# A change to a kernel

A Trainium2 kernel in Tile for eight cores. Each change is traced through the code before it is run; then its result is given, and at the end why.

## The inputs

From the reference program:

~~~python
kernel_name = 'mk_seq_postln_d1_jaxref_r8_fe4c9a'
~~~

The reference program's inputs, by name, type and shape, before any split over the cores:

~~~text
L0_attn_X: bfloat16 [32, 256, 128]
L0_attn_Wq: bfloat16 [2, 8, 128, 16]
L0_attn_Wk: bfloat16 [2, 8, 128, 16]
L0_attn_Wv: bfloat16 [2, 8, 128, 16]
L0_attn_W_G: bfloat16 [2, 128, 128]
L0_attn_W_O: bfloat16 [2, 128, 128]
L0_attn_gn_w: bfloat16 [2, 128]
L0_attn_gn_b: bfloat16 [2, 128]
L0_attn_ln1_w: bfloat16 [2, 128]
L0_attn_ln1_b: bfloat16 [2, 128]
L0_attn_ln2_w: bfloat16 [2, 128]
L0_attn_ln2_b: bfloat16 [2, 128]
L0_attn_ffn_w1: bfloat16 [2, 128, 512]
L0_attn_ffn_b1: bfloat16 [2, 512]
L0_attn_ffn_w2: bfloat16 [2, 512, 128]
L0_attn_ffn_b2: bfloat16 [2, 128]
L0_ffn_ln_g: bfloat16 [128]
L0_ffn_ln_b: bfloat16 [128]
L0_ffn_wq: bfloat16 [128, 128]
L0_ffn_wk: bfloat16 [128, 128]
L0_ffn_wv: bfloat16 [128, 128]
L0_ffn_wo: bfloat16 [128, 128]
L0_ffn_gate_w: bfloat16 [8, 128]
L0_ffn_w1: bfloat16 [8, 128, 512]
L0_ffn_b1: bfloat16 [8, 512]
L0_ffn_w2: bfloat16 [8, 512, 128]
L0_ffn_b2: bfloat16 [8, 128]
~~~

## The kernel

This version passes the check below.

~~~python
import numpy as np
import ml_dtypes
import concourse.bass as bass
from concourse import mybir
F32 = mybir.dt.float32
BF16 = mybir.dt.bfloat16
I32 = mybir.dt.int32
OP = mybir.AluOpType
AF = mybir.ActivationFunctionType
X = mybir.AxisListType.X
EPS = 1e-5
D = 128
L = 256
HEADS = 8
HD = 16
def input_shard_spec():
    c8 = ("core_a", "core_b", "hbm")
    c4 = ("core_b", "hbm")
    return {
        "L0_attn_X": (c8, None, None),
        "L0_ffn_w1": (c4, None, None),
        "L0_ffn_b1": (c4, None),
        "L0_ffn_w2": (c4, None, None),
        "L0_ffn_b2": (c4, None),
    }
def _tables():
    half = HD // 2
    pos = np.arange(L, dtype=np.float64)
    base = (np.arange(0, HD, 2, dtype=np.float64) + 0.4 * HD) / (1.4 * HD)
    sc = base[None, :] ** (pos / 512.0)[:, None]
    inv = 1.0 / 10000.0 ** (np.arange(half, dtype=np.float64) / half)
    ang = pos[:, None] * inv[None, :]
    gam = (1.0 - np.exp(np.linspace(np.log(1 / 32), np.log(1 / 64), HEADS))).astype(np.float32)
    lg = np.log(gam.astype(np.float64))
    sgn = np.tile(np.array([-1.0, 1.0]), half)
    dup = lambda t: np.repeat(t, 2, axis=-1)
    out = []
    for s, g in ((sc, 1.0), (1.0 / sc, -1.0)):
        c = dup(np.cos(ang) * s)
        n = dup(np.sin(ang) * s) * sgn[None, :]
        dec = np.exp(g * lg[:, None] * (pos - 128.0)[None, :])
        for t in (c, n):
            full = dec[:, :, None] * t[None, :, :]
            out.append(full.transpose(0, 2, 1).reshape(D, L))
    return np.stack(out, axis=1)
def _constants():
    tab = _tables()
    p = np.arange(128)
    ident = np.eye(128)
    caus = (p[None, :] >= p[:, None]).astype(np.float64)
    blk = (p[None, :] // HD == p[:, None] // HD).astype(np.float64)
    ones32 = np.zeros((128, 8, 32))
    for j in range(8):
        ones32[:, j, 4 * j : 4 * j + 4] = 1.0
    bf = np.concatenate(
        [tab.reshape(128, -1), ident, caus, blk, ones32.reshape(128, -1)], axis=1
    ).astype(ml_dtypes.bfloat16)
    m2 = np.stack([(p // HD) % 2 == 0, (p // HD) % 2 == 1], axis=1)
    m8 = np.stack([(p // 4) % 8 == j for j in range(8)], axis=1)
    f = np.concatenate([m2, m8], axis=1).astype(np.float32)
    return bf, f
def kernel(tc, ins, outs):
    nc = tc.nc
    V, S, P, T = nc.vector, nc.scalar, nc.gpsimd, nc.tensor
    cb_np, cf_np = _constants()
    cb_d = nc.inline_tensor(cb_np, name="kconst_bf")
    cf_d = nc.inline_tensor(cf_np, name="kconst_f32")
    groups = [[0], [1], [2, 3]]
    with (
        tc.sbuf_pool(name="const", bufs=1) as cp,
        tc.sbuf_pool(name="work", bufs=2) as wp,
        tc.sbuf_pool(name="keep", bufs=1) as kp,
        tc.sbuf_pool(name="expp", bufs=4) as ep,
        tc.psum_pool(name="psA", bufs=2) as pa,
        tc.psum_pool(name="psB", bufs=4) as pb,
    ):
        x0 = cp.tile([128, 8, 128], BF16, name="x0")
        xd = ins["L0_attn_X"][:, :, :].rearrange("b (t p) d -> p (b t) d", p=128)
        for g in groups:
            a, b = g[0] * 2, g[-1] * 2 + 2
            nc.sync.dma_start(out=x0[:, a:b, :], in_=xd[:, a:b, :])
        cb = cp.tile([128, cb_np.shape[1]], BF16, name="cb")
        nc.scalar.dma_start(out=cb[:], in_=cb_d[:, :])
        cf = cp.tile([128, cf_np.shape[1]], F32, name="cf")
        nc.scalar.dma_start(out=cf[:], in_=cf_d[:, :])
        tabs = [cb[:, 256 * i : 256 * i + 256] for i in range(4)]
        ident = cb[:, 1024:1152]
        caus = cb[:, 1152:1280]
        blk = cb[:, 1280:1408]
        ones32 = cb[:, 1408:1664].rearrange("p (j c) -> p j c", j=8)
        m2 = cf[:, 0:2]
        m8 = cf[:, 2:10]
        def load(name, src, shape, dt=BF16, eng=None):
            t = cp.tile(shape, dt, name=name)
            (eng or nc.sync).dma_start(out=t[:], in_=src)
            return t
        def colvec(name, src, eng=None):
            raw = load(name + "_r", src.rearrange("l d -> d l"), [128, src.shape[0]], eng=eng)
            return raw
        hw = {}
        for n in ("Wq", "Wk", "Wv"):
            t = cp.tile([128, 2, 128], BF16, name=n)
            for l in range(2):
                nc.gpsimd.dma_start(
                    out=t[:, l, :].rearrange("d (h e) -> d h e", h=HEADS),
                    in_=ins["L0_attn_" + n][l, :, :, :].rearrange("h d e -> d h e"),
                )
            hw[n] = t
        WG = load("WG", ins["L0_attn_W_G"][:, :, :].rearrange("l d e -> d l e"), [128, 2, 128])
        WO = load("WO", ins["L0_attn_W_O"][:, :, :].rearrange("l d e -> d l e"), [128, 2, 128])
        vecs_src = ["gn_w", "gn_b", "ln1_w", "ln1_b", "ln2_w", "ln2_b"]
        vraw = cp.tile([128, 6, 2], BF16, name="vraw")
        for i, n in enumerate(vecs_src):
            nc.scalar.dma_start(out=vraw[:, i, :], in_=ins["L0_attn_" + n][:, :].rearrange("l d -> d l"))
        vf = cp.tile([128, 6, 2], F32, name="vf")
        P.tensor_copy(out=vf[:], in_=vraw[:])
        gnw, gnb, l1w, l1b, l2w, l2b = (
            [vf[:, i, l : l + 1] for l in range(2)] for i in range(6)
        )
        W1 = load("W1", ins["L0_attn_ffn_w1"][:, :, :].rearrange("l d f -> d l f"), [128, 2, 512])
        W2 = load("W2", ins["L0_attn_ffn_w2"][:, :, :].rearrange("l (k p) d -> p l k d", p=128), [128, 2, 4, 128])
        b1r = load("b1r", ins["L0_attn_ffn_b1"][:, :].rearrange("l (k p) -> p l k", p=128), [128, 2, 4])
        b1 = cp.tile([128, 2, 4], F32, name="b1")
        P.tensor_copy(out=b1[:], in_=b1r[:])
        b2 = load("b2", ins["L0_attn_ffn_b2"][:, :].partition_broadcast(128), [128, 2, 128])
        lgr = cp.tile([128, 2], BF16, name="lgr")
        nc.sync.dma_start(out=lgr[:, 0:1], in_=ins["L0_ffn_ln_g"][:].unsqueeze(1))
        nc.sync.dma_start(out=lgr[:, 1:2], in_=ins["L0_ffn_ln_b"][:].unsqueeze(1))
        lg = cp.tile([128, 2], F32, name="lg")
        P.tensor_copy(out=lg[:], in_=lgr[:])
        fw = {n: load(n, ins["L0_ffn_" + n][:, :], [128, 128]) for n in ("wq", "wk", "wv", "wo")}
        E1 = load("E1", ins["L0_ffn_w1"][:, :, :].rearrange("l d f -> d l f"), [128, 2, 512])
        E2 = load("E2", ins["L0_ffn_w2"][:, :, :].rearrange("l (k p) d -> p l k d", p=128), [128, 2, 4, 128])
        e1r = load("e1r", ins["L0_ffn_b1"][:, :].rearrange("l (k p) -> p l k", p=128), [128, 2, 4])
        e1 = cp.tile([128, 2, 4], F32, name="e1")
        P.tensor_copy(out=e1[:], in_=e1r[:])
        e2 = load("e2", ins["L0_ffn_b2"][:, :].partition_broadcast(128), [128, 2, 128])
        hs = {}
        for n in ("Wq", "Wk"):
            t = cp.tile([128, 2, 128], BF16, name=n + "s")
            src = hw[n][:].rearrange("d l (a two) -> d l a two", two=2)
            dst = t[:].rearrange("d l (a two) -> d l a two", two=2)
            for l in range(2):
                P.tensor_copy(out=dst[:, l, :, 0], in_=src[:, l, :, 1])
                P.tensor_copy(out=dst[:, l, :, 1], in_=src[:, l, :, 0])
            hs[n] = t
        WvC = cp.tile([128, 2, 128], BF16, name="WvC")
        vm = cp.tile([128, 16], F32, name="vm")
        for l in range(2):
            V.tensor_reduce(
                out=vm[:, 8 * l : 8 * l + 8],
                in_=hw["Wv"][:, l, :].rearrange("d (h e) -> d h e", h=8), axis=X, op=OP.add,
            )
            V.scalar_tensor_tensor(
                out=WvC[:, l, :].rearrange("d (h e) -> d h e", h=8),
                in0=vm[:, 8 * l : 8 * l + 8].unsqueeze(2).to_broadcast([128, 8, 16]),
                scalar=-1.0 / HD,
                in1=hw["Wv"][:, l, :].rearrange("d (h e) -> d h e", h=8),
                op0=OP.mult, op1=OP.add,
            )
        WOh = cp.tile([128, 2, 128], BF16, name="WOh")
        WOb = cp.tile([128, 2, 128], BF16, name="WOb")
        P.tensor_scalar(out=WOh[:], in0=WO[:], scalar1=0.5, scalar2=1.0, op0=OP.mult, op1=OP.mult)
        for l in range(2):
            P.tensor_scalar(out=WOb[:, l, :], in0=WO[:, l, :], scalar1=gnb[l], scalar2=0.5, op0=OP.mult, op1=OP.mult)
        wqh = cp.tile([128, 128], BF16, name="wqh")
        P.tensor_scalar(out=wqh[:], in0=fw["wq"][:], scalar1=0.5, scalar2=1.0, op0=OP.mult, op1=OP.mult)
        vexp = []
        for gi, g in enumerate(groups):
            t = kp.tile([128, 2 * len(g), 4, 8, 32], BF16, name=f"vexp{gi}")
            P.memset(t[:].rearrange("p a b c d -> p (a b c d)").bitcast(I32), 0)
            vexp.append(t)
        def rsqrt_into(y, v, n, tag, eps=EPS, scale=1.0):
            ve = wp.tile([128, 64], F32, tag="rs_ve", name="rs_ve")[:, 0:n]
            V.tensor_scalar(out=ve, in0=v, scalar1=scale, scalar2=eps, op0=OP.mult, op1=OP.add)
            yi = wp.tile([128, 64], F32, tag="rs_y0", name="rs_y0")[:, 0:n]
            V.tensor_scalar(
                out=yi.bitcast(I32), in0=ve.bitcast(I32), scalar1=-0.5, scalar2=float(0x5F3759DF),
                op0=OP.mult, op1=OP.add,
            )
            for it in range(2):
                a = wp.tile([128, 64], F32, tag="rs_a", name="rs_a")[:, 0:n]
                V.scalar_tensor_tensor(out=a, in0=yi, scalar=-0.5, in1=yi, op0=OP.mult, op1=OP.mult)
                V.tensor_tensor(out=a, in0=a, in1=ve, op=OP.mult)
                yo = y if it == 1 else wp.tile([128, 64], F32, tag="rs_y1", name="rs_y1")[:, 0:n]
                V.scalar_tensor_tensor(out=yo, in0=a, scalar=1.5, in1=yi, op0=OP.add, op1=OP.mult)
                yi = yo
        def ln_stats(src, nt):
            st = wp.tile([128, 4, 6], F32, tag="bst", name="bst")
            mv = wp.tile([128, 4, 2], F32, tag="bmv", name="bmv")
            for t in range(nt):
                V.bn_stats(out=st[:, t, :], in_=src[:, t, :])
                V.bn_aggr(out=mv[:, t, :], in_=st[:, t, :])
            return mv
        def ln_norm(dst, src, mv, r, nt):
            for t in range(nt):
                V.tensor_scalar(
                    out=dst[:, t, :], in0=src[:, t, :], scalar1=mv[:, t, 0:1], scalar2=r[:, t : t + 1],
                    op0=OP.subtract, op1=OP.mult,
                )
        def transp(src, nt):
            ps = pb.tile([128, 512], F32, tag="B", name="psT")
            v = ps[:].bitcast(BF16)[:, 0 : nt * 128]
            for t in range(nt):
                T.transpose(v[:, t * 128 : t * 128 + 128], src[:, t, :], ident)
            return v
        def layernorm_T(src, nt, w, b, tag):
            mv = ln_stats(src, nt)
            r = wp.tile([128, 4], F32, tag="lnr", name="lnr")
            rsqrt_into(r[:, 0:nt], mv[:, 0:nt, 1], nt, tag)
            xn = wp.tile([128, 4, 128], BF16, tag="xn", name="xn")
            ln_norm(xn, src, mv, r, nt)
            ps = transp(xn, nt)
            hT = wp.tile([128, 512], BF16, tag="hT", name="hT")[:, 0 : nt * 128]
            V.tensor_scalar(out=hT, in0=ps, scalar1=w, scalar2=b, op0=OP.mult, op1=OP.add)
            return hT
        def psB():
            return pb.tile([128, 512], F32, tag="B", name="psB")
        def psA():
            return pa.tile([128, 2, 512], F32, tag="A", name="psA")
        def ffn(hT, nt, w1, bias, w2, b2t, resid):
            N = nt * 128
            gt = wp.tile([128, 4, 512], BF16, tag="gelu", name="gelu")
            for hf in range(2):
                ps = psA()
                for k in range(2):
                    T.matmul(ps[:, k, 0:N], lhsT=w1[:, (2 * hf + k) * 128 : (2 * hf + k) * 128 + 128], rhs=hT, start=True, stop=True)
                for k in range(2):
                    kk = 2 * hf + k
                    S.activation(gt[:, kk, 0:N], ps[:, k, 0:N], AF.Gelu, bias=bias[:, kk : kk + 1], scale=1.0)
            ps = psB()
            o = ps[:, 0:N]
            o3 = o.rearrange("p (t d) -> p t d", d=128)
            for i, rr in enumerate(resid):
                T.matmul(o3, lhsT=ident, rhs=rr, start=(i == 0), stop=False, skip_group_check=True)
            T.matmul(o3, lhsT=ident, rhs=b2t.unsqueeze(1).to_broadcast([128, nt, 128]), start=False, stop=False, skip_group_check=True)
            for t in range(nt):
                for k in range(4):
                    T.matmul(
                        o[:, t * 128 : t * 128 + 128], lhsT=gt[:, k, t * 128 : t * 128 + 128], rhs=w2[:, k, :],
                        start=False, stop=(k == 3), skip_group_check=True,
                    )
            return o3
        def retention(l, xin, g, gi):
            nb = len(g)
            nt = 2 * nb
            N = nt * 128
            hT = layernorm_T(xin, nt, l1w[l], l1b[l], "ln1")
            qk = []
            for n, (tcs, tsn) in (("Wq", tabs[0:2]), ("Wk", tabs[2:4])):
                pc, pr = psB(), psB()
                T.matmul(pc[:, 0:N], lhsT=hw[n][:, l, :], rhs=hT, start=True, stop=True)
                T.matmul(pr[:, 0:N], lhsT=hs[n][:, l, :], rhs=hT, start=True, stop=True)
                a = wp.tile([128, 512], BF16, tag="rotA", name="rotA")[:, 0:N]
                b = wp.tile([128, 512], BF16, tag="rotB", name="rotB")[:, 0:N]
                v3 = lambda t: t.rearrange("p (b n) -> p b n", n=L)
                bc = lambda t: t.unsqueeze(1).to_broadcast([128, nb, L])
                V.tensor_tensor(out=v3(a), in0=v3(pc[:, 0:N]), in1=bc(tcs), op=OP.mult)
                V.tensor_tensor(out=v3(b), in0=v3(pr[:, 0:N]), in1=bc(tsn), op=OP.mult)
                q = wp.tile([128, 512], BF16, tag="rot" + n, name="rot" + n)[:, 0:N]
                V.tensor_tensor(out=q, in0=a, in1=b, op=OP.add)
                qk.append(q)
            q, k = qk
            pg = psB()
            T.matmul(pg[:, 0:N], lhsT=WG[:, l, :], rhs=hT, start=True, stop=True)
            th = wp.tile([128, 512], BF16, tag="th", name="th")[:, 0:N]
            S.activation(th, pg[:, 0:N], AF.Tanh, scale=0.5)
            g2 = wp.tile([128, 512], BF16, tag="g2", name="g2")[:, 0:N]
            V.scalar_tensor_tensor(out=g2, in0=th, scalar=1.0, in1=pg[:, 0:N], op0=OP.add, op1=OP.mult)
            pv = psB()
            for t in range(nt):
                T.matmul(pv[:, t * 128 : t * 128 + 128], lhsT=hT[:, t * 128 : t * 128 + 128], rhs=WvC[:, l, :], start=True, stop=True)
            v = wp.tile([128, 4, 128], BF16, tag="v", name="v")
            S.activation(v[:, 0:nt, :], pv[:, 0:N].rearrange("p (t d) -> p t d", d=128), AF.Copy)
            kE = wp.tile([128, 2, 512], BF16, tag="kE", name="kE")
            for i in range(2):
                P.tensor_scalar(out=kE[:, i, 0:N], in0=k, scalar1=m2[:, i : i + 1], scalar2=1.0, op0=OP.mult, op1=OP.mult)
            pk = psB()[:].bitcast(BF16)
            for b in range(nb):
                T.transpose(pk[:, b * 128 : b * 128 + 128], k[:, b * L : b * L + 128], ident)
            kt = wp.tile([128, 2, 128], BF16, tag="kt", name="kt")
            S.activation(kt[:, 0:nb, :], pk[:, 0 : nb * 128].rearrange("p (t d) -> p t d", d=128), AF.Copy)
            pst = psB()
            for b in range(nb):
                T.matmul(pst[:, b * 128 : b * 128 + 128], lhsT=kt[:, b, :], rhs=v[:, 2 * b, :], start=True, stop=True)
            st = wp.tile([128, 2, 128], BF16, tag="st", name="st")
            V.tensor_tensor(
                out=st[:, 0:nb, :], in0=pst[:, 0 : nb * 128].rearrange("p (t d) -> p t d", d=128),
                in1=blk.unsqueeze(1).to_broadcast([128, nb, 128]), op=OP.mult,
            )
            py = psB()
            y4 = py[:, 0:N]
            for b in range(nb):
                pm = []
                for gp in range(2):
                    ps = psA()
                    for c in range(2):
                        for va in range(2):
                            for gg in range(2):
                                r0 = 32 * (2 * gp + gg)
                                tok = b * L + c * 128
                                T.matmul(
                                    ps[:, gg, (2 * c + va) * 128 : (2 * c + va) * 128 + 128],
                                    lhsT=kE[r0 : r0 + 32, va, tok : tok + 128], rhs=q[r0 : r0 + 32, tok : tok + 128],
                                    start=True, stop=True,
                                )
                    m = wp.tile([128, 8, 128], BF16, tag="pm", name="pm", bufs=4)
                    V.tensor_tensor(
                        out=m[:], in0=ps[:].rearrange("p a (c n) -> p (a c) n", n=128),
                        in1=caus.unsqueeze(1).to_broadcast([128, 8, 128]), op=OP.mult,
                    )
                    pm.append(m)
                for c in range(2):
                    t = 2 * b + c
                    if c == 1:
                        T.matmul(y4[:, t * 128 : t * 128 + 128], lhsT=q[:, t * 128 : t * 128 + 128], rhs=st[:, b, :], start=True, stop=False, skip_group_check=True)
                    for h in range(8):
                        m = pm[h // 4]
                        sl = ((h // 2) % 2) * 4 + 2 * c + h % 2
                        T.matmul(
                            y4[:, t * 128 + 16 * h : t * 128 + 16 * h + 16], lhsT=m[:, sl, :], rhs=v[:, t, 16 * h : 16 * h + 16],
                            start=(c == 0), stop=True, skip_group_check=True,
                        )
            sq = wp.tile([128, 512], F32, tag="sq", name="sq")[:, 0:N]
            S.activation(sq, y4, AF.Square)
            ss = wp.tile([128, 32], F32, tag="ss", name="ss")[:, 0 : nt * 8]
            V.tensor_reduce(out=ss, in_=sq.rearrange("p (a e) -> p a e", e=16), axis=X, op=OP.add)
            rg = wp.tile([128, 32], F32, tag="rg", name="rg")[:, 0 : nt * 8]
            rsqrt_into(rg, ss, nt * 8, "gn", scale=1.0 / HD)
            z = wp.tile([128, 4, 128], BF16, tag="z", name="z")
            V.tensor_tensor(
                out=z[:, 0:nt, :].rearrange("p t (h e) -> p (t h) e", e=16),
                in0=y4.rearrange("p (a e) -> p a e", e=16), in1=rg.unsqueeze(2).to_broadcast([128, nt * 8, 16]), op=OP.mult,
            )
            pz = transp(z, nt)
            u = wp.tile([128, 512], BF16, tag="u", name="u")[:, 0:N]
            V.scalar_tensor_tensor(out=u, in0=pz, scalar=gnw[l], in1=g2, op0=OP.mult, op1=OP.mult)
            po = psB()
            o3 = po[:, 0:N].rearrange("p (t d) -> p t d", d=128)
            T.matmul(o3, lhsT=ident, rhs=xin[:, 0:nt, :], start=True, stop=False, skip_group_check=True)
            for t in range(nt):
                s = slice(t * 128, t * 128 + 128)
                T.matmul(po[:, s], lhsT=g2[:, s], rhs=WOb[:, l, :], start=False, stop=False, skip_group_check=True)
                T.matmul(po[:, s], lhsT=u[:, s], rhs=WOh[:, l, :], start=False, stop=True, skip_group_check=True)
            x1 = wp.tile([128, 4, 128], BF16, tag="x1", name="x1")
            S.activation(x1[:, 0:nt, :], o3, AF.Copy)
            h2 = layernorm_T(x1, nt, l2w[l], l2b[l], "ln2")
            resid = [x1[:, 0:nt, :]]
            if l == 1:
                a = g[0] * 2
                resid.append(x0[:, a : a + nt, :])
            return ffn(h2, nt, W1[:, l, :], b1[:, l, :], W2[:, l, :, :], b2[:, l, :], resid)
        def softmax_attn(z3, g, gi):
            nb = len(g)
            nt = 2 * nb
            N = nt * 128
            mv = ln_stats(z3, nt)
            r1 = wp.tile([128, 4], F32, tag="lnr", name="lnr")
            rsqrt_into(r1[:, 0:nt], mv[:, 0:nt, 1], nt, "m1")
            xm = kp.tile([128, nt, 128], BF16, name=f"xm{gi}")
            ln_norm(xm, z3, mv, r1, nt)
            v2 = wp.tile([128, 4], F32, tag="v2", name="v2")
            V.tensor_tensor(out=v2[:, 0:nt], in0=r1[:, 0:nt], in1=r1[:, 0:nt], op=OP.mult)
            V.tensor_tensor(out=v2[:, 0:nt], in0=v2[:, 0:nt], in1=mv[:, 0:nt, 1], op=OP.mult)
            r2 = wp.tile([128, 4], F32, tag="lnr2", name="lnr2")
            rsqrt_into(r2[:, 0:nt], v2[:, 0:nt], nt, "m2")
            xn = wp.tile([128, 4, 128], BF16, tag="xn", name="xn")
            for t in range(nt):
                V.tensor_scalar(out=xn[:, t, :], in0=xm[:, t, :], scalar1=r2[:, t : t + 1], scalar2=None, op0=OP.mult)
            ps = transp(xn, nt)
            xT = wp.tile([128, 512], BF16, tag="hT", name="hT")[:, 0:N]
            V.tensor_scalar(out=xT, in0=ps, scalar1=lg[:, 0:1], scalar2=lg[:, 1:2], op0=OP.mult, op1=OP.add)
            pq = psB()
            T.matmul(pq[:, 0:N], lhsT=wqh[:], rhs=xT, start=True, stop=True)
            q = kp.tile([128, N], BF16, name=f"q{gi}")
            V.tensor_copy(out=q[:], in_=pq[:, 0:N])
            pk = psB()
            T.matmul(pk[:, 0:N], lhsT=fw["wk"][:], rhs=xT, start=True, stop=True)
            k = kp.tile([128, N], BF16, name=f"k{gi}")
            V.tensor_copy(out=k[:], in_=pk[:, 0:N])
            kx = kp.tile([128, 8, N], BF16, name=f"kx{gi}")
            for j in range(8):
                eng = V if j % 2 == 0 else P
                eng.tensor_scalar(out=kx[:, j, :], in0=k[:], scalar1=m8[:, j : j + 1], scalar2=1.0, op0=OP.mult, op1=OP.mult)
            pv = psB()
            for t in range(nt):
                T.matmul(pv[:, t * 128 : t * 128 + 128], lhsT=xT[:, t * 128 : t * 128 + 128], rhs=fw["wv"][:], start=True, stop=True)
            for t in range(nt):
                dst = vexp[gi][:, t, :, :, :].rearrange("p c j d -> p c (j d)")
                dst = bass.AP(dst.tensor, dst.offset, [list(dst.ap[0]), [256, 4], [36, 8], [1, 4]])
                V.tensor_copy(out=dst, in_=pv[:, t * 128 : t * 128 + 128].rearrange("p (c j d) -> p c j d", c=4, j=8))
            oT = kp.tile([128, N], BF16, name=f"oT{gi}")
            for b in range(nb):
                acc = psB()
                qs = slice(b * L, b * L + L)
                for j in range(8):
                    pts = []
                    for rp in range(2):
                        ps = psA()
                        for kb in range(2):
                            for rr in range(2):
                                r0 = 32 * (2 * rp + rr)
                                T.matmul(
                                    ps[:, rr, kb * L : kb * L + L],
                                    lhsT=kx[r0 : r0 + 32, j, b * L + kb * 128 : b * L + kb * 128 + 128],
                                    rhs=q[r0 : r0 + 32, qs], start=True, stop=True,
                                )
                        pt = ep.tile([128, 2, 512], BF16, tag="pt", name="pt")
                        S.activation(pt[:], ps[:], AF.Exp)
                        pts.append(pt)
                    for kb in range(2):
                        for r in range(4):
                            rhs = pts[r // 2][:, r % 2, kb * L : kb * L + L]
                            first = j == 0 and kb == 0
                            last = j == 7 and kb == 1
                            T.matmul(
                                acc[32 * r : 32 * r + 32, 0:L], lhsT=vexp[gi][:, 2 * b + kb, r, j, :], rhs=rhs,
                                start=first, stop=last, skip_group_check=True, tile_position=(0, 32 * r),
                            )
                        for r in range(4):
                            rhs = pts[r // 2][:, r % 2, kb * L : kb * L + L]
                            T.matmul(
                                acc[32 * r : 32 * r + 32, L : 2 * L], lhsT=ones32[:, j, :], rhs=rhs,
                                start=False, stop=last, skip_group_check=True, tile_position=(0, 32 * r),
                            )
                rc = wp.tile([128, 256], F32, tag="rc", name="rc")
                V.reciprocal(out=rc[:], in_=acc[:, L : 2 * L])
                V.tensor_tensor(out=oT[:, qs], in0=acc[:, 0:L], in1=rc[:], op=OP.mult)
            return xm, oT
        def moe(xm, oT, g, gi):
            nb = len(g)
            nt = 2 * nb
            N = nt * 128
            e = g[0] // 2
            ps = psB()
            T.matmul(ps[:, 0:N], lhsT=fw["wo"][:], rhs=oT[:], start=True, stop=False, skip_group_check=True)
            for t in range(nt):
                T.matmul(ps[:, t * 128 : t * 128 + 128], lhsT=xm[:, t, :], rhs=ident, start=False, stop=True, skip_group_check=True)
            xf = wp.tile([128, 512], BF16, tag="xf", name="xf")[:, 0:N]
            V.tensor_copy(out=xf, in_=ps[:, 0:N])
            z3 = ffn(xf, nt, E1[:, e, :], e1[:, e, :], E2[:, e, :, :], e2[:, e, :], [xm[:, :, :]])
            mv = ln_stats(z3, nt)
            r = wp.tile([128, 4], F32, tag="lnr", name="lnr")
            rsqrt_into(r[:, 0:nt], mv[:, 0:nt, 1], nt, "f")
            y = kp.tile([128, nt, 128], BF16, name=f"y{gi}")
            ln_norm(y, z3, mv, r, nt)
            return y
        od = outs[0][:, :, :].rearrange("(r b) (t p) d -> p r (b t) d", r=8, p=128)
        zs = []
        for gi, g in enumerate(groups):
            nt = 2 * len(g)
            a = g[0] * 2
            o3 = retention(0, x0[:, a : a + nt, :], g, gi)
            x2 = wp.tile([128, 4, 128], BF16, tag="x2", name="x2")
            S.activation(x2[:, 0:nt, :], o3, AF.Copy)
            o3 = retention(1, x2, g, gi)
            xm, oT = softmax_attn(o3, g, gi)
            zs.append((xm, oT))
        for gi, g in enumerate(groups):
            nt = 2 * len(g)
            y = moe(zs[gi][0], zs[gi][1], g, gi)
            ev = kp.tile([128, 8, nt * 128], BF16, name=f"ev{gi}")
            with tc.collective(replica_groups=[list(range(8))], shared_outs=[ev[:]], sems=1) as cc:
                (recv,) = cc.sems
                inc = cc.remote_dma_broadcast_einops(
                    ev[:], y[:].rearrange("p t d -> p (t d)"), remote_sem=recv, repeat="R p f -> S p R f"
                )
                cc.wait_inc(recv, inc, acquire=[ev[:]])
            a = g[0] * 2
            for t in range(nt):
                (nc.sync if t % 2 == 0 else nc.scalar).dma_start(
                    out=od[:, :, a + t, :], in_=ev[:, :, t * 128 : t * 128 + 128]
                )
~~~

## The check

Each version is built for the chip and then run in the instruction-level simulator with its race detector on. The run must end, and the outputs must be finite and agree with the reference within bounds. A version can fail by a data race, a semaphore race, a deadlock, NaN or inf, wrong values, a read of memory that it has not written, or a refusal by the build. The simulator fills memory that was never written with NaN and refuses most reads of bytes that still belong to an earlier tile. Tile gives a tile its slot at its first write; tiles of one tag take their slots in the order in which the code first writes them, while other ready work may be reordered; a deadlock over slots is found when the kernel is built. The race detector takes semaphore waits and drains, with what follows from them, as order. Queue order serves between TensorE's matmuls and transposes, except in the row-tile case below; on another engine it does not order a compute instruction's write after an earlier compute instruction's read, whatever the distance. It also counts as data races, when nothing orders them, two engines on one PSUM bank and 32-partition quadrant, reads included; two matmuls from different row tiles of one tiling mode into one bank and quadrant; and two Pool instructions in which different Q7 cores both read or both write the same 16 partitions, the cores being counted from each operand's start partition. A wait on an engine's compute instruction covers its earlier compute instructions. Most reads of SBUF or PSUM bytes last written under another tensor's name are refused, padding included.

## Change 1, to the kernel above

~~~diff
--- before.py
+++ after.py
@@ -49,11 +49,8 @@
     ident = np.eye(128)
     caus = (p[None, :] >= p[:, None]).astype(np.float64)
     blk = (p[None, :] // HD == p[:, None] // HD).astype(np.float64)
-    ones32 = np.zeros((128, 8, 32))
-    for j in range(8):
-        ones32[:, j, 4 * j : 4 * j + 4] = 1.0
     bf = np.concatenate(
-        [tab.reshape(128, -1), ident, caus, blk, ones32.reshape(128, -1)], axis=1
+        [ident, tab.reshape(128, -1), caus, blk], axis=1
     ).astype(ml_dtypes.bfloat16)
     m2 = np.stack([(p // HD) % 2 == 0, (p // HD) % 2 == 1], axis=1)
     m8 = np.stack([(p // 4) % 8 == j for j in range(8)], axis=1)
@@ -68,108 +65,104 @@
     groups = [[0], [1], [2, 3]]
     with (
         tc.sbuf_pool(name="const", bufs=1) as cp,
-        tc.sbuf_pool(name="work", bufs=2) as wp,
+        tc.sbuf_pool(name="work", bufs=3) as wp,
         tc.sbuf_pool(name="keep", bufs=1) as kp,
         tc.sbuf_pool(name="expp", bufs=4) as ep,
         tc.psum_pool(name="psA", bufs=2) as pa,
-        tc.psum_pool(name="psB", bufs=4) as pb,
+        tc.psum_pool(name="psB", bufs=3) as pb,
+        tc.psum_pool(name="psC", bufs=1) as pc,
     ):
         x0 = cp.tile([128, 8, 128], BF16, name="x0")
         xd = ins["L0_attn_X"][:, :, :].rearrange("b (t p) d -> p (b t) d", p=128)
-        for g in groups:
-            a, b = g[0] * 2, g[-1] * 2 + 2
-            nc.sync.dma_start(out=x0[:, a:b, :], in_=xd[:, a:b, :])
         cb = cp.tile([128, cb_np.shape[1]], BF16, name="cb")
-        nc.scalar.dma_start(out=cb[:], in_=cb_d[:, :])
         cf = cp.tile([128, cf_np.shape[1]], F32, name="cf")
-        nc.scalar.dma_start(out=cf[:], in_=cf_d[:, :])
-        tabs = [cb[:, 256 * i : 256 * i + 256] for i in range(4)]
-        ident = cb[:, 1024:1152]
+        ident = cb[:, 0:128]
+        tabs = [cb[:, 128 + 256 * i : 384 + 256 * i] for i in range(4)]
         caus = cb[:, 1152:1280]
         blk = cb[:, 1280:1408]
-        ones32 = cb[:, 1408:1664].rearrange("p (j c) -> p j c", j=8)
         m2 = cf[:, 0:2]
         m8 = cf[:, 2:10]
         def load(name, src, shape, dt=BF16, eng=None):
             t = cp.tile(shape, dt, name=name)
             (eng or nc.sync).dma_start(out=t[:], in_=src)
             return t
-        def colvec(name, src, eng=None):
-            raw = load(name + "_r", src.rearrange("l d -> d l"), [128, src.shape[0]], eng=eng)
-            return raw
-        hw = {}
-        for n in ("Wq", "Wk", "Wv"):
-            t = cp.tile([128, 2, 128], BF16, name=n)
-            for l in range(2):
-                nc.gpsimd.dma_start(
-                    out=t[:, l, :].rearrange("d (h e) -> d h e", h=HEADS),
-                    in_=ins["L0_attn_" + n][l, :, :, :].rearrange("h d e -> d h e"),
-                )
-            hw[n] = t
-        WG = load("WG", ins["L0_attn_W_G"][:, :, :].rearrange("l d e -> d l e"), [128, 2, 128])
+        def loadx(g, eng):
+            a, b = g[0] * 2, g[-1] * 2 + 2
+            eng.dma_start(out=x0[:, a:b, :], in_=xd[:, a:b, :])
+        hw = {n: cp.tile([128, 2, 128], BF16, name=n) for n in ("Wq", "Wk", "Wv")}
+        def loadw(n, l, eng):
+            eng.dma_start(
+                out=hw[n][:, l, :].rearrange("d (h e) -> d h e", h=HEADS),
+                in_=ins["L0_attn_" + n][l, :, :, :].rearrange("h d e -> d h e"),
+            )
+        vs = cp.tile([30, 128], BF16, name="vs")
+        loadx(groups[0], nc.sync)
+        nc.scalar.dma_start(out=cb[:, 0:128], in_=cb_d[:, 0:128])
+        nc.scalar.dma_start(out=vs[0:2, :], in_=ins["L0_attn_ln1_w"][:, :])
+        nc.scalar.dma_start(out=vs[2:4, :], in_=ins["L0_attn_ln1_b"][:, :])
+        loadw("Wq", 0, nc.sync)
+        loadw("Wk", 0, nc.sync)
+        nc.scalar.dma_start(out=vs[4:6, :], in_=ins["L0_attn_gn_w"][:, :])
+        nc.scalar.dma_start(out=vs[6:8, :], in_=ins["L0_attn_gn_b"][:, :])
+        nc.sync.dma_start(out=vs[8:10, :], in_=ins["L0_attn_ln2_w"][:, :])
+        nc.sync.dma_start(out=vs[10:12, :], in_=ins["L0_attn_ln2_b"][:, :])
+        nc.scalar.dma_start(out=vs[12:20, :], in_=ins["L0_attn_ffn_b1"][:, :].rearrange("l (k p) -> (l k) p", p=128))
+        nc.sync.dma_start(out=vs[20:28, :], in_=ins["L0_ffn_b1"][:, :].rearrange("l (k p) -> (l k) p", p=128))
+        nc.sync.dma_start(out=vs[28:29, :], in_=ins["L0_ffn_ln_g"][:].unsqueeze(0))
+        nc.sync.dma_start(out=vs[29:30, :], in_=ins["L0_ffn_ln_b"][:].unsqueeze(0))
+        nc.scalar.dma_start(out=cb[:, 128:1408], in_=cb_d[:, 128:1408])
+        loadw("Wv", 0, nc.sync)
+        WG = load("WG", ins["L0_attn_W_G"][:, :, :].rearrange("l d e -> d l e"), [128, 2, 128], eng=nc.scalar)
+        nc.sync.dma_start(out=cf[:], in_=cf_d[:, :])
         WO = load("WO", ins["L0_attn_W_O"][:, :, :].rearrange("l d e -> d l e"), [128, 2, 128])
-        vecs_src = ["gn_w", "gn_b", "ln1_w", "ln1_b", "ln2_w", "ln2_b"]
-        vraw = cp.tile([128, 6, 2], BF16, name="vraw")
-        for i, n in enumerate(vecs_src):
-            nc.scalar.dma_start(out=vraw[:, i, :], in_=ins["L0_attn_" + n][:, :].rearrange("l d -> d l"))
-        vf = cp.tile([128, 6, 2], F32, name="vf")
-        P.tensor_copy(out=vf[:], in_=vraw[:])
-        gnw, gnb, l1w, l1b, l2w, l2b = (
-            [vf[:, i, l : l + 1] for l in range(2)] for i in range(6)
-        )
+        for g in groups[1:]:
+            loadx(g, nc.sync)
         W1 = load("W1", ins["L0_attn_ffn_w1"][:, :, :].rearrange("l d f -> d l f"), [128, 2, 512])
         W2 = load("W2", ins["L0_attn_ffn_w2"][:, :, :].rearrange("l (k p) d -> p l k d", p=128), [128, 2, 4, 128])
-        b1r = load("b1r", ins["L0_attn_ffn_b1"][:, :].rearrange("l (k p) -> p l k", p=128), [128, 2, 4])
-        b1 = cp.tile([128, 2, 4], F32, name="b1")
-        P.tensor_copy(out=b1[:], in_=b1r[:])
         b2 = load("b2", ins["L0_attn_ffn_b2"][:, :].partition_broadcast(128), [128, 2, 128])
-        lgr = cp.tile([128, 2], BF16, name="lgr")
-        nc.sync.dma_start(out=lgr[:, 0:1], in_=ins["L0_ffn_ln_g"][:].unsqueeze(1))
-        nc.sync.dma_start(out=lgr[:, 1:2], in_=ins["L0_ffn_ln_b"][:].unsqueeze(1))
-        lg = cp.tile([128, 2], F32, name="lg")
-        P.tensor_copy(out=lg[:], in_=lgr[:])
+        for n in ("Wq", "Wk", "Wv"):
+            loadw(n, 1, nc.sync)
         fw = {n: load(n, ins["L0_ffn_" + n][:, :], [128, 128]) for n in ("wq", "wk", "wv", "wo")}
         E1 = load("E1", ins["L0_ffn_w1"][:, :, :].rearrange("l d f -> d l f"), [128, 2, 512])
         E2 = load("E2", ins["L0_ffn_w2"][:, :, :].rearrange("l (k p) d -> p l k d", p=128), [128, 2, 4, 128])
-        e1r = load("e1r", ins["L0_ffn_b1"][:, :].rearrange("l (k p) -> p l k", p=128), [128, 2, 4])
-        e1 = cp.tile([128, 2, 4], F32, name="e1")
-        P.tensor_copy(out=e1[:], in_=e1r[:])
         e2 = load("e2", ins["L0_ffn_b2"][:, :].partition_broadcast(128), [128, 2, 128])
-        hs = {}
-        for n in ("Wq", "Wk"):
-            t = cp.tile([128, 2, 128], BF16, name=n + "s")
-            src = hw[n][:].rearrange("d l (a two) -> d l a two", two=2)
-            dst = t[:].rearrange("d l (a two) -> d l a two", two=2)
-            for l in range(2):
-                P.tensor_copy(out=dst[:, l, :, 0], in_=src[:, l, :, 1])
-                P.tensor_copy(out=dst[:, l, :, 1], in_=src[:, l, :, 0])
-            hs[n] = t
+        vf = cp.tile([128, 30], F32, name="vf")
+        pvs = pb.tile([128, 512], F32, tag="B", name="pvs")[:].bitcast(BF16)
+        T.transpose(pvs[:, 0:30], vs[:, :], ident[0:30, 0:30])
+        V.tensor_copy(out=vf[:], in_=pvs[:, 0:30])
+        l1w, l1b, gnw, gnb, l2w, l2b = ([vf[:, 2 * i + l : 2 * i + l + 1] for l in range(2)] for i in range(6))
+        b1 = vf[:, 12:20].rearrange("p (l k) -> p l k", l=2)
+        e1 = vf[:, 20:28].rearrange("p (l k) -> p l k", l=2)
+        lg = vf[:, 28:30]
+        hs = {n: cp.tile([128, 2, 128], BF16, name=n + "s") for n in ("Wq", "Wk")}
         WvC = cp.tile([128, 2, 128], BF16, name="WvC")
         vm = cp.tile([128, 16], F32, name="vm")
-        for l in range(2):
-            V.tensor_reduce(
-                out=vm[:, 8 * l : 8 * l + 8],
-                in_=hw["Wv"][:, l, :].rearrange("d (h e) -> d h e", h=8), axis=X, op=OP.add,
-            )
+        WOh = cp.tile([128, 2, 128], BF16, name="WOh")
+        WOb = cp.tile([128, 2, 128], BF16, name="WOb")
+        zero = cp.tile([128, 128], BF16, name="zero")
+        def prep(l):
+            for n in ("Wq", "Wk"):
+                src = hw[n][:, l, :].rearrange("d (a two) -> d a two", two=2)
+                dst = hs[n][:, l, :].rearrange("d (a two) -> d a two", two=2)
+                e = V if l == 0 else P
+                e.tensor_copy(out=dst[:, :, 0], in_=src[:, :, 1])
+                e.tensor_copy(out=dst[:, :, 1], in_=src[:, :, 0])
+            w3 = hw["Wv"][:, l, :].rearrange("d (h e) -> d h e", h=8)
+            V.tensor_reduce(out=vm[:, 8 * l : 8 * l + 8], in_=w3, axis=X, op=OP.add)
             V.scalar_tensor_tensor(
                 out=WvC[:, l, :].rearrange("d (h e) -> d h e", h=8),
                 in0=vm[:, 8 * l : 8 * l + 8].unsqueeze(2).to_broadcast([128, 8, 16]),
-                scalar=-1.0 / HD,
-                in1=hw["Wv"][:, l, :].rearrange("d (h e) -> d h e", h=8),
-                op0=OP.mult, op1=OP.add,
-            )
-        WOh = cp.tile([128, 2, 128], BF16, name="WOh")
-        WOb = cp.tile([128, 2, 128], BF16, name="WOb")
-        P.tensor_scalar(out=WOh[:], in0=WO[:], scalar1=0.5, scalar2=1.0, op0=OP.mult, op1=OP.mult)
-        for l in range(2):
+                scalar=-1.0 / HD, in1=w3, op0=OP.mult, op1=OP.add,
+            )
+            P.tensor_scalar(out=WOh[:, l, :], in0=WO[:, l, :], scalar1=0.5, scalar2=1.0, op0=OP.mult, op1=OP.mult)
             P.tensor_scalar(out=WOb[:, l, :], in0=WO[:, l, :], scalar1=gnb[l], scalar2=0.5, op0=OP.mult, op1=OP.mult)
         wqh = cp.tile([128, 128], BF16, name="wqh")
-        P.tensor_scalar(out=wqh[:], in0=fw["wq"][:], scalar1=0.5, scalar2=1.0, op0=OP.mult, op1=OP.mult)
-        vexp = []
-        for gi, g in enumerate(groups):
-            t = kp.tile([128, 2 * len(g), 4, 8, 32], BF16, name=f"vexp{gi}")
-            P.memset(t[:].rearrange("p a b c d -> p (a b c d)").bitcast(I32), 0)
-            vexp.append(t)
+        vaug = [kp.tile([128, 2 * len(g), 32, 5], BF16, name=f"vaug{gi}") for gi, g in enumerate(groups)]
+        def prep2():
+            P.tensor_scalar(out=wqh[:], in0=fw["wq"][:], scalar1=0.5, scalar2=1.0, op0=OP.mult, op1=OP.mult)
+            P.memset(zero[:], 0.0)
+            for gi, g in enumerate(groups):
+                P.memset(vaug[gi][:, :, :, 4], 1.0)
         def rsqrt_into(y, v, n, tag, eps=EPS, scale=1.0):
             ve = wp.tile([128, 64], F32, tag="rs_ve", name="rs_ve")[:, 0:n]
             V.tensor_scalar(out=ve, in0=v, scalar1=scale, scalar2=eps, op0=OP.mult, op1=OP.add)
@@ -248,15 +241,15 @@
             hT = layernorm_T(xin, nt, l1w[l], l1b[l], "ln1")
             qk = []
             for n, (tcs, tsn) in (("Wq", tabs[0:2]), ("Wk", tabs[2:4])):
-                pc, pr = psB(), psB()
-                T.matmul(pc[:, 0:N], lhsT=hw[n][:, l, :], rhs=hT, start=True, stop=True)
-                T.matmul(pr[:, 0:N], lhsT=hs[n][:, l, :], rhs=hT, start=True, stop=True)
+                p1, p2 = psB(), psB()
+                T.matmul(p1[:, 0:N], lhsT=hw[n][:, l, :], rhs=hT, start=True, stop=True)
+                T.matmul(p2[:, 0:N], lhsT=hs[n][:, l, :], rhs=hT, start=True, stop=True)
                 a = wp.tile([128, 512], BF16, tag="rotA", name="rotA")[:, 0:N]
                 b = wp.tile([128, 512], BF16, tag="rotB", name="rotB")[:, 0:N]
                 v3 = lambda t: t.rearrange("p (b n) -> p b n", n=L)
                 bc = lambda t: t.unsqueeze(1).to_broadcast([128, nb, L])
-                V.tensor_tensor(out=v3(a), in0=v3(pc[:, 0:N]), in1=bc(tcs), op=OP.mult)
-                V.tensor_tensor(out=v3(b), in0=v3(pr[:, 0:N]), in1=bc(tsn), op=OP.mult)
+                V.tensor_tensor(out=v3(a), in0=v3(p1[:, 0:N]), in1=bc(tcs), op=OP.mult)
+                V.tensor_tensor(out=v3(b), in0=v3(p2[:, 0:N]), in1=bc(tsn), op=OP.mult)
                 q = wp.tile([128, 512], BF16, tag="rot" + n, name="rot" + n)[:, 0:N]
                 V.tensor_tensor(out=q, in0=a, in1=b, op=OP.add)
                 qk.append(q)
@@ -350,7 +343,7 @@
                 a = g[0] * 2
                 resid.append(x0[:, a : a + nt, :])
             return ffn(h2, nt, W1[:, l, :], b1[:, l, :], W2[:, l, :, :], b2[:, l, :], resid)
-        def softmax_attn(z3, g, gi):
+        def softmax_pre(z3, g, gi):
             nb = len(g)
             nt = 2 * nb
             N = nt * 128
@@ -385,48 +378,57 @@
             pv = psB()
             for t in range(nt):
                 T.matmul(pv[:, t * 128 : t * 128 + 128], lhsT=xT[:, t * 128 : t * 128 + 128], rhs=fw["wv"][:], start=True, stop=True)
-            for t in range(nt):
-                dst = vexp[gi][:, t, :, :, :].rearrange("p c j d -> p c (j d)")
-                dst = bass.AP(dst.tensor, dst.offset, [list(dst.ap[0]), [256, 4], [36, 8], [1, 4]])
-                V.tensor_copy(out=dst, in_=pv[:, t * 128 : t * 128 + 128].rearrange("p (c j d) -> p c j d", c=4, j=8))
+            V.tensor_copy(
+                out=vaug[gi][:, :, :, 0:4], in_=pv[:, 0:N].rearrange("p (t h d) -> p t h d", t=nt, d=4)
+            )
             oT = kp.tile([128, N], BF16, name=f"oT{gi}")
-            for b in range(nb):
-                acc = psB()
-                qs = slice(b * L, b * L + L)
-                for j in range(8):
-                    pts = []
-                    for rp in range(2):
-                        ps = psA()
+            return xm, q, kx, oT
+        def attention(items):
+            work = [(it, j, rp) for it in items for j in range(8) for rp in range(2)]
+            pss = {}
+            def scores(i):
+                (gi, b, q, kx, oT), j, rp = work[i]
+                ps = psA()
+                for kb in range(2):
+                    for rr in range(2):
+                        r0 = 32 * (2 * rp + rr)
+                        T.matmul(
+                            ps[:, rr, kb * L : kb * L + L],
+                            lhsT=kx[r0 : r0 + 32, j, b * L + kb * 128 : b * L + kb * 128 + 128],
+                            rhs=q[r0 : r0 + 32, b * L : b * L + L], start=True, stop=True,
+                        )
+                pss[i] = ps
+            acc = None
+            scores(0)
+            scores(1)
+            for i in range(len(work)):
+                (gi, b, q, kx, oT), j, rp = work[i]
+                pt = ep.tile([128, 2, 512], BF16, tag="pt", name="pt")
+                S.activation(pt[:], pss.pop(i)[:], AF.Exp)
+                if i + 2 < len(work):
+                    scores(i + 2)
+                if i % 16 == 0:
+                    acc = pc.tile([128, 512], F32, tag="acc", name="acc")
+                    T.matmul(acc[:, 0:320], lhsT=zero[:], rhs=cb[:, 0:320], start=True, stop=False, skip_group_check=True)
+                for rr in range(2):
+                    h = 8 * (2 * rp + rr) + j
+                    for qb in range(2):
                         for kb in range(2):
-                            for rr in range(2):
-                                r0 = 32 * (2 * rp + rr)
-                                T.matmul(
-                                    ps[:, rr, kb * L : kb * L + L],
-                                    lhsT=kx[r0 : r0 + 32, j, b * L + kb * 128 : b * L + kb * 128 + 128],
-                                    rhs=q[r0 : r0 + 32, qs], start=True, stop=True,
-                                )
-                        pt = ep.tile([128, 2, 512], BF16, tag="pt", name="pt")
-                        S.activation(pt[:], ps[:], AF.Exp)
-                        pts.append(pt)
-                    for kb in range(2):
-                        for r in range(4):
-                            rhs = pts[r // 2][:, r % 2, kb * L : kb * L + L]
-                            first = j == 0 and kb == 0
-                            last = j == 7 and kb == 1
                             T.matmul(
-                                acc[32 * r : 32 * r + 32, 0:L], lhsT=vexp[gi][:, 2 * b + kb, r, j, :], rhs=rhs,
-                                start=first, stop=last, skip_group_check=True, tile_position=(0, 32 * r),
+                                acc[:, qb * 160 + 5 * h : qb * 160 + 5 * h + 5],
+                                lhsT=pt[:, rr, kb * L + qb * 128 : kb * L + qb * 128 + 128],
+                                rhs=vaug[gi][:, 2 * b + kb, h, :], start=False, stop=(kb == 1), skip_group_check=True,
                             )
-                        for r in range(4):
-                            rhs = pts[r // 2][:, r % 2, kb * L : kb * L + L]
-                            T.matmul(
-                                acc[32 * r : 32 * r + 32, L : 2 * L], lhsT=ones32[:, j, :], rhs=rhs,
-                                start=False, stop=last, skip_group_check=True, tile_position=(0, 32 * r),
-                            )
-                rc = wp.tile([128, 256], F32, tag="rc", name="rc")
-                V.reciprocal(out=rc[:], in_=acc[:, L : 2 * L])
-                V.tensor_tensor(out=oT[:, qs], in0=acc[:, 0:L], in1=rc[:], op=OP.mult)
-            return xm, oT
+                if i % 16 == 15:
+                    a4 = acc[:, 0:320].rearrange("p (a e) -> p a e", e=5)
+                    rc = wp.tile([128, 64], F32, tag="rc", name="rc")
+                    V.reciprocal(out=rc[:], in_=a4[:, :, 4])
+                    on = wp.tile([128, 2, 128], BF16, tag="on", name="on")
+                    V.tensor_tensor(
+                        out=on[:].rearrange("p t (h d) -> p (t h) d", d=4), in0=a4[:, :, 0:4],
+                        in1=rc[:].unsqueeze(2).to_broadcast([128, 64, 4]), op=OP.mult,
+                    )
+                    V.tensor_copy(out=oT[:, b * L : b * L + L], in_=transp(on, 2))
         def moe(xm, oT, g, gi):
             nb = len(g)
             nt = 2 * nb
@@ -447,18 +449,24 @@
             return y
         od = outs[0][:, :, :].rearrange("(r b) (t p) d -> p r (b t) d", r=8, p=128)
         zs = []
+        prep(0)
+        st = {}
         for gi, g in enumerate(groups):
             nt = 2 * len(g)
             a = g[0] * 2
+            if gi == 1:
+                prep2()
             o3 = retention(0, x0[:, a : a + nt, :], g, gi)
             x2 = wp.tile([128, 4, 128], BF16, tag="x2", name="x2")
             S.activation(x2[:, 0:nt, :], o3, AF.Copy)
+            if gi == 0:
+                prep(1)
             o3 = retention(1, x2, g, gi)
-            xm, oT = softmax_attn(o3, g, gi)
-            zs.append((xm, oT))
+            zs.append(softmax_pre(o3, g, gi))
+        attention([(gi, bi, zs[gi][1], zs[gi][2], zs[gi][3]) for gi, g in enumerate(groups) for bi in range(len(g))])
         for gi, g in enumerate(groups):
             nt = 2 * len(g)
-            y = moe(zs[gi][0], zs[gi][1], g, gi)
+            y = moe(zs[gi][0], zs[gi][3], g, gi)
             ev = kp.tile([128, 8, nt * 128], BF16, name=f"ev{gi}")
             with tc.collective(replica_groups=[list(range(8))], shared_outs=[ev[:]], sems=1) as cc:
                 (recv,) = cc.sems
~~~

### Trace

1. The hunks, in order.
 - `_constants`: `ones32` goes and `ident` moves to the front, so `cb` is 1408 columns wide.
 - Pools: `work` bufs 2→3, `psB` 4→3, new `psC` with 1 buffer.
 - Loads: reordered over sync and scalar; twelve small vectors go to rows of `vs` [30,128], which is transposed to `vf` [128,30].
 - Weight preparation: split into `prep(l)` and `prep2()`; `vexp` becomes `vaug` [128, nt, 32, 5]; new `zero`.
 - `retention`: `pc, pr` renamed `p1, p2`.
 - `softmax_attn`: split into `softmax_pre` and `attention(items)`, with `acc` in `psC` and a new tile `on`.
 - Main loop: `prep(0)` first, `prep2()` at `gi == 1`, `prep(1)` inside `gi == 0`, attention after the loop.

2. Constants. The columns are `ident` 0:128, tables 128:1152, `caus` 1152:1280 and `blk` 1280:1408. `tabs[3]` is 896:1152, which agrees. The two DMAs, 0:128 and 128:1408, cover the tile.

3. PSUM space. `psA` takes 2 slots of 2 banks, `psB` takes 3 banks and `psC` takes 1. The sum is 8, the number the Trainium skill's page "PSUM — Partial Sum Buffer" gives per partition. It fits exactly.

4. Do three `psB` slots deadlock? In `retention` the Q pair holds two slots until its products are read, and the K pair follows. `pg`, `pv`, `pk`, `pst` each drain by a copy or product. `py` stays live across the score products, which are in `psA`. Then `pz` and `po` come, with `py` already read for `z`. No point needs four live tiles, and each release depends only on earlier reads.

5. `vs`. Rows 0:2 ln1_w, 2:4 ln1_b, 4:6 gn_w, 6:8 gn_b, 8:10 ln2_w, 10:12 ln2_b, 12:20 attention b1, 20:28 expert b1, 28 and 29 ln_g and ln_b. All 30 rows are written. The unpacking `l1w, l1b, gnw, gnb, l2w, l2b` at column `2 * i + l` matches that order. The bf16 transpose writes 30 columns, an even count with unit step, so its pairs are aligned words. The copy out is a VectorE read of PSUM, legal there. Values match the former vectors.

6. `prep(0)` runs before the loop and fills the layer 0 halves of `hs`, `WvC`, `WOh`, `WOb`. `retention(0, ...)` reads those halves. `prep(1)` sits after group 0's layer 0 and before `retention(1, x2, g, gi)`, so the layer 1 halves precede their first read in code order. This part closes.

7. `prep2`. Its writes are `wqh`, `zero` and column 4 of each `vaug`. Who reads them, and when? The loop by hand:
 - gi = 0: the test `if gi == 1` is false, so nothing is written. `retention(0, ...)`, `x2`, `prep(1)`, `retention(1, ...)`, then `zs.append(softmax_pre(o3, g, gi))`.
 - Inside `softmax_pre` the unchanged line is `T.matmul(pq[:, 0:N], lhsT=wqh[:], rhs=xT, start=True, stop=True)`, with N = 256.
 - gi = 1: `prep2()` runs, and only here does `P.tensor_scalar(out=wqh[:], ...)` appear.
 - gi = 2: `wqh` is already written.
 Is there another writer of `wqh`? The old write at the definition, `P.tensor_scalar(out=wqh[:], in0=fw["wq"][:], ...)`, is removed by the diff; the new code leaves only `wqh = cp.tile(...)`. So the group 0 query projection reads a tile with no write before it in the code.

8. Can scheduling bring the later write ahead? Dependencies follow the traced order: the matmul at gi = 0 comes first, and the later write becomes a write after that read. It therefore cannot move in front. A tile also gets its slot at its first write, so at this read `wqh` has none. The read is of memory never written, on every schedule. Were the bytes nevertheless read, they would be NaN fill.

9. The other two writes of `prep2`. `vaug[0][:, :, :, 0:4]` is written by `V.tensor_copy` at gi = 0 and column 4 at gi = 1; the elements are disjoint, and the readers are in `attention`, after both. `zero` is first read in `attention` too. Those two close, which leaves `wqh` alone.

10. Attention. `scores(0)` and `scores(1)` fill the two `psA` slots; `scores(2)` follows Exp(0), whose read frees slot 0. At i = 15 `acc` is read, and at i = 16 a new `acc` waits for that. The last trip, i = 63, issues no further scores. The `rr` 0 and 1 products come from different row tiles but go to different banks of `ps`. `psA` and `acc` hold separate banks, so Exp and the `acc` matmuls do not meet.

11. Accumulation. The product with `zero` starts the bank and writes 0 over columns 0:320, setting the bits; all later ones use `start=False` and add. Head h = 8(2rp+rr)+j selects columns 5h..5h+4, matching `vaug[..., h, :]` and feature rows 4h..4h+3. With qb·160 the top is 160+155+5 = 320. Column 4 holds the sum of exponentials, and its reciprocal normalises. The layout into `on` and then `oT` agrees.

12. Weighing. Slots, banks, layout and accumulation hold. One fault stands, and it is certain: group 0 reads `wqh` before anything writes it, in the simulator or already while the kernel is traced. The forecast is a read of memory never written; NaN would be the sequel only if that read were let through.

Verdict before the run: it reads memory that it has not written, or goes out of bounds (chance of passing: 3 in 100).

### Result

The version read memory that it had not written, or went out of bounds.

~~~text
concourse.bass_interp.WorkerFailure: Worker process crashed during simulation: 1 (exit code 1), 2 (exit code 1), 3 (exit code 1), 4 (exit code 1), 5 (exit code 1), 6 (exit code 1), 7 (exit code 1), 8 (exit code 1)
Worker 1 raised RuntimeError: Attempt to read data for sbuf tensor wqh_179 (id: 33) accessed memory that's uninitialized
(The other workers' errors are in this exception's `raised`, and on stderr.)
~~~

## Trying a fix

Step 7 already found this fault. The message names `wqh_179`, uninitialized on worker 1: group 0's query projection in `softmax_pre` reads `wqh[:]` while its only write waits for `if gi == 1`. The repair must put `prep2()` before `softmax_pre` at gi = 0; after `prep(1)` keeps it deferred.

~~~diff
--- before.py
+++ after.py
@@ -455,6 +455,4 @@
             nt = 2 * len(g)
             a = g[0] * 2
-            if gi == 1:
-                prep2()
             o3 = retention(0, x0[:, a : a + nt, :], g, gi)
             x2 = wp.tile([128, 4, 128], BF16, tag="x2", name="x2")
@@ -462,4 +460,5 @@
             if gi == 0:
                 prep(1)
+                prep2()
             o3 = retention(1, x2, g, gi)
             zs.append(softmax_pre(o3, g, gi))
~~~

`prep2()` now runs once, in group 0, after layer 0 and before `retention(1, ...)`, so `wqh` is written before its first reader. The writes to `zero` and column 4 of `vaug` still precede `attention`; in group 0 the memset now comes before the copy of columns 0:4, on disjoint elements. No tile or PSUM slot is added. The main risk is a fault in the new attention that the first one hid; the trace speaks against it. Chance of passing: 88 in 100.

The patched version passed the check.

The pass confirms that `wqh` is written before group 0's read and that no other fault stopped the simulation; the patched version was not run on a chip. The patch cures the fault and keeps the split of `prep` and `prep2`. It gives up the deferral of `zero` and the `vaug` column to group 1; having only the `wqh` line run with `prep(1)` would have kept that. The repair therefore did not have to move all of `prep2()`, as the text before the patch says; only the write of `wqh` had to come before `softmax_pre` at gi = 0.

## Why change 1 failed

The rule is that a tile's first read must follow a write in the traced code order; a later write is ordered behind that read and cannot supply it. That a read with no write before it fails comes from the check's own statement on memory never written; that the later write stays behind the read is step 8's point. Before the change, the scaling of `fw["wq"]` stood in straight-line code ahead of the loop, which protected every group. A chip would be harmed too (not run): by the code, group 0's query projection would multiply by whatever SBUF held there, giving wrong scores for that group.

The trace in hindsight. The forecast was right. Steps 7 and 8 decided it, and both hold.

One statement is false. Step 1 counts "twelve small vectors"; the loads into `vs` number ten (`ln1_w`, `ln1_b`, `gn_w`, `gn_b`, `ln2_w`, `ln2_b`, two `ffn_b1`, `ln_g`, `ln_b`), for the 30 rows that step 5 lists correctly.

The result settles the doubt left in step 12, simulator or tracing: the refusal came during simulation. The pass of the patched version supports, in the check, the closings of steps 4, 10 and 11. It does not test the order that step 9 describes, because the patch moves the writes of `zero` and of column 4 of `vaug` to an earlier place.

To carry over. When set-up writes are moved from straight-line code into a helper called inside a loop under a trip condition, list each tile the helper writes and find the first trip that reads it; that read must come after the call in code order, unless other code has already written the bytes that it reads.
